# A change to a kernel

A Trainium2 kernel in raw Bass. Each change is traced through the code before it is run; then its result is given, and at the end why.

## The inputs

From the reference program:

~~~python
kernel_name = 'mk_macaron_d1_jaxref_r8_b293f8'
~~~

The reference program's inputs, by name, type and shape:

~~~text
L0_attn_x: float32 [2, 2048, 128]
L0_attn_rope_cos: float32 [508, 4]
L0_attn_rope_sin: float32 [508, 4]
L0_attn_wq: float32 [128, 128]
L0_attn_wk: float32 [128, 128]
L0_attn_wv: float32 [128, 128]
L0_attn_wo: float32 [128, 128]
L0_attn_q_norm_w: float32 [8]
L0_attn_k_norm_w: float32 [8]
L0_ffn_gate_w: float32 [8, 128]
L0_ffn_w_gate: float32 [8, 128, 176]
L0_ffn_w_up: float32 [8, 128, 176]
L0_ffn_w_down: float32 [8, 176, 128]
L0_ffn_sw_gate: float32 [128, 176]
L0_ffn_sw_up: float32 [128, 176]
L0_ffn_sw_down: float32 [176, 128]
L0_ffn_shared_gate_w: float32 [1, 128]
~~~

## The kernel

This version passes the check below. Parts that the changes do not touch are left out, as marked.

~~~python
from contextlib import ExitStack
import concourse.bass as bass
from concourse import mybir
F32 = mybir.dt.float32
F32R = mybir.dt.float32r
BF16 = mybir.dt.bfloat16
ALU = mybir.AluOpType
ACT = mybir.ActivationFunctionType
AX = mybir.AxisListType
P = 128
D = 128
BATCH, SEQ = 2, 2048
T = BATCH * SEQ
NT = T // P
BLK = 512
NB = T // BLK
TPB = BLK // P
BPS = SEQ // BLK
E = 8
I = 176
R = (E + 1) * I
CH = -(-R // P)
TAIL = R - (CH - 1) * P
TAIL_UP = P // 2
assert 0 < TAIL <= TAIL_UP and E * I <= (CH - 1) * P
HEADS, HD = 16, 8
HD1 = HD + 1
BH = BATCH * HEADS
PATCH = 508
KT = SEQ // P
LN_EPS, RMS_EPS = 1e-5, 1e-6
BUFS = 3
PROBS = 4
W_DMAS = (3, 2, 3)
PRIME = 1
PAIRS = [(0, 0), (0, 1), (0, 2), (1, 0), (1, 1), (2, 0)]
KR = len(PAIRS) * HD
MR = 3
# ... lines 39 to 41 left out
def flat(a):
    return a[:] if len(a.shape) == 2 else a[:].rearrange("p c d -> p (c d)")
def prime(eng, *sems):
    for s in sems:
        eng.sem_inc(s, PRIME)
def build(nc, x_in, rope_cos, rope_sin, wq, wk, wv, wo, q_norm_w, k_norm_w, gate_w, w_gate, w_up,
          w_down, sw_gate, sw_up, sw_down, shared_gate_w, c_ident, c_expert_rows, c_block_rows,
          c_dim_rows, c_pair_rows, c_head_mean, c_swap, c_rank, out):
    x_dram = x_in.rearrange("b (n p) d -> p (b n) d", p=P)
# ... lines 51 to 58 stand in the diff
            return ctx.enter_context(nc.sbuf_tensor(name, shape, dt))
        def sem(name):
            return ctx.enter_context(nc.semaphore(name))
        ps = ctx.enter_context(nc.psum_tensor("ps", [P, 8, BLK], F32))
        x = sb("x", [P, NT, D])
        stats = sb("stats", [P, NT, 6])
        xnT = [sb("xnT" + part, [P, T], F32R) for part in ("_hi", "_lo")]
        wgate = [sb("wgate" + part, [P, CH * P], F32R) for part in ("_hi", "_lo")]
        wup = [sb("wup" + part, [P, CH * P], F32R) for part in ("_hi", "_lo")]
        wdown = [sb("wdown" + part, [P, CH, D], F32R) for part in ("_hi", "_lo")]
        ident = sb("ident", [P, P])
        identb = sb("identb", [P, P], BF16)
        expert_rows = sb("expert_rows", [3 * (E + 1), CH * P], BF16)
        block_rows = sb("block_rows", [P, NB, P])
        head_mean = sb("head_mean", [P, HEADS])
# ... lines 74 to 79 left out
        woT = sb("woT", [P, D])
        norm_w = sb("norm_w", [P, 2])
        rope = sb("rope", [P, 2, BLK])
        logits = sb("logits", [P, NT, E + 1])
        combT = sb("combT", [3 * (E + 1), T], BF16)
        v = sb("v", [P, BATCH, HEADS, KT, HD])
        q_head = [sb(f"q_head{i}", [P, SEQ], BF16) for i in range(BUFS)]
        k_head = [sb(f"k_head{i}", [P, SEQ], BF16) for i in range(BUFS)]
        vals = [sb(f"vals{i}", [P, KT, 32]) for i in range(BUFS)]
        with ExitStack() as weights_ctx:
            raw_w = [weights_ctx.enter_context(nc.sbuf_tensor("raw_" + w, [P, CH * P], F32))
                     for w in ("wgate", "wup", "wdown")]
            w_loaded = [sem("ld_" + w) for w in ("wgate", "wup", "wdown")]
            loaded = sem("ld_loaded")
            load_phase(nc, sem, sb, locals())
            norm_phase(nc, sem, "n1", ps, x, stats, xnT, ident, gateT, logits,
                       weights=list(zip(raw_w, (wgate, wup, wdown), w_loaded, W_DMAS)),
                       late=(loaded, 16 * 4))
        routing_phase(nc, sem, "r1", ps, logits, rank, identb, combT)
        expert_phase(nc, sem, "e1", ps, x, xnT, wgate, wup, wdown, expert_rows, combT, ident,
                     stats=stats)
        norm_phase(nc, sem, "n2", ps, x, stats, xnT, ident)
        qk_loaded = [sem(f"qk_loaded{i}") for i in range(BUFS)]
# ... lines 103 to 111 stand in the diff
                     out_dram=out_dram)
def load_phase(nc, sem, sb, g):
    ps, ident, raw_w = g["ps"], g["ident"], g["raw_w"]
    x_loaded = [sem(f"ld_x_loaded{i}") for i in range(4)]
    consts = sem("ld_consts")
    filled = sem("ld_filled")
    turned = sem("ld_turned")
    copied = sem("ld_copied")
    lows = sem("ld_lows")
    with ExitStack() as tmp:
        def tb(name, shape, dt=F32):
            return tmp.enter_context(nc.sbuf_tensor(name, shape, dt))
        raw = tb("ld_raw", [P, 4, D])
        raw_gate = tb("ld_gate", [E + 1, D])
        raw_rope = tb("ld_rope", [P, 2, TPB, HD // 2])
        ropeT = tb("ld_ropeT", [HD // 2, 2, BLK])
        rows32 = tb("ld_rows32", [3 * (E + 1), CH * P])
        dim_rows = tb("ld_dim_rows", [HD, P])
        pair_rows = tb("ld_pair_rows", [HD // 2, 2, P])
        raw_nw = tb("ld_nw", [HD, 2])
        first_turned = P - (PATCH - (TPB - 1) * P)
        block = tmp.enter_context(nc.Block())
        @block.sync
        def _(sp):
# ... lines 136 to 151 left out
            w_loaded, loaded = g["w_loaded"], g["loaded"]
# ... lines 153 to 159 left out
            assert full * P == E * I and (CH - full - 1) * P < I <= (CH - full) * P
# ... lines 161 to 165 left out
            sp.dma_start(g["block_rows"][:], g["c_block_rows"]).then_inc(loaded, 16)
            sp.dma_start(g["head_mean"][:], g["c_head_mean"]).then_inc(loaded, 16)
            sp.dma_start(g["swap"][:], g["c_swap"]).then_inc(loaded, 16)
            sp.dma_start(g["rank"][:], g["c_rank"]).then_inc(loaded, 16)
            sp.wait_ge(consts, 16 * 16)
        @block.gpsimd
        def _(pool):
            for i in range(BUFS):
                pool.memset(g["q_head"][i][:], 0.0)
                pool.memset(g["k_head"][i][:], 1.0)
        @block.scalar
        def _(act):
            n = NT // 4
            for i in range(4):
                act.dma_start(g["x"][:, i * n:(i + 1) * n, :],
                              g["x_dram"][:, i * n:(i + 1) * n, :]).then_inc(x_loaded[i], 16)
        @block.tensor
        def _(pe):
            pe.wait_ge(consts, 16 * 16)
            for i in range(4):
                pe.transpose(ps[:, i, 0:D], raw[:, i, :], ident[:]).then_inc(turned, 1)
            pe.transpose(ps[:, 4, 0:E + 1], raw_gate[:], ident[0:E + 1, 0:E + 1]).then_inc(turned, 1)
            pe.matmul(ps[:, 5, 0:2], dim_rows[:], raw_nw[:], start=True, stop=True).then_inc(turned, 1)
            for i in range(2):
                for n in range(TPB):
                    last = pe.transpose(ps[0:HD // 2, 6 + i, n * P:(n + 1) * P], raw_rope[:, i, n, :], ident[:])
                last.then_inc(turned, 1)
            pe.wait_ge(lows, 4)
            for i in range(2):
                pe.wait_ge(copied, 7 + i)
                pe.matmul(ps[:, i, :], pair_rows[:, i, :], ropeT[:, i, :], start=True, stop=True).then_inc(turned, 1)
        @block.vector
        def _(dve):
# ... lines 199 to 206 left out
            for i in range(BUFS):
                dve.memset(g["vals"][i][:, :, HD:HD1], 1.0)
                dve.memset(g["vals"][i][:, :, HD1:32], 0.0)
            for n in range(NT):
                if n % (NT // 4) == 0:
                    dve.wait_ge(x_loaded[n // (NT // 4)], 16)
                dve.bn_stats(g["stats"][:, n, :], g["x"][:, n, :])
# ... lines 214 to 216 left out
            for parts, made in small:
                dve.tensor_copy(parts[HI][:, 0:made.shape[-1]], made).then_inc(copied, 1)
            dve.tensor_copy(g["woT"][:], ps[:, 3, 0:D]).then_inc(copied, 1)
            dve.tensor_scalar(g["norm_w"][:, 0:1], ps[:, 5, 0:1], float(HD) ** -0.5, None, ALU.mult).then_inc(copied, 1)
            for i in range(2):
                dve.wait_ge(turned, 7 + i)
                dve.tensor_copy(ropeT[:, i, :], ps[0:HD // 2, 6 + i, :]).then_inc(copied, 1)
            dve.wait_ge(copied, 4)
            for parts, made in small:
                n = made.shape[-1]
                dve.tensor_tensor(parts[LO][:, 0:n], made, parts[HI][:, 0:n].bitcast(F32), ALU.subtract).then_inc(lows, 1)
            dve.tensor_copy(g["norm_w"][:, 1:2], ps[:, 5, 1:2])
            dve.tensor_copy(g["identb"][:], ident[:])
# ... lines 230 to 233 left out
def norm_phase(nc, sem, tag, ps, x, stats, xnT, ident, gateT=None, logits=None,
# ... lines 235 to 245 left out
    kept = sem(tag + "_kept")
    TURNED, SCORED, BACK, BANKS = 0, 3, 5, 3
    NE = E + 1
    with ExitStack() as tmp:
        def tb(name, shape):
            return tmp.enter_context(nc.sbuf_tensor(f"{tag}_{name}", shape, F32))
# ... lines 252 to 256 left out
        spread = tb("spread", [P, NT])
# ... lines 258 to 261 left out
        scoresT = tb("scoresT", [NE, 2, BLK])
        block = tmp.enter_context(nc.Block())
        @block.vector
        def _(dve):
            even, odd = stats[:, :, 0:3], stats[:, :, 3:6]
            dve.tensor_tensor(total[:], even[:, :, 1], odd[:, :, 1], ALU.add).then_inc(step, 1)
            dve.tensor_tensor(diff[:], even[:, :, 1], odd[:, :, 1], ALU.subtract).then_inc(step, 1)
            dve.tensor_tensor(within[:], even[:, :, 2], odd[:, :, 2], ALU.add).then_inc(step, 1)
            dve.wait_ge(step, 3)
            dve.scalar_tensor_tensor(between[:], diff[:], 0.25, diff[:], ALU.mult, ALU.mult).then_inc(step, 1)
            dve.tensor_scalar(spread[:], within[:], 1.0 / D, LN_EPS, ALU.mult, ALU.add).then_inc(step, 1)
            dve.tensor_scalar(mean[:], total[:], 0.5, None, ALU.mult).then_inc(step, 1)
            dve.wait_ge(step, 6)
            dve.tensor_tensor(var[:], between[:], spread[:], ALU.add).then_inc(step, 1)
            dve.wait_ge(rooted, 1)
            dve.reciprocal(rstd[:], std[:]).then_inc(step, 1)
            dve.wait_ge(step, 8)
            def low(b):
                dve.wait_ge(rounded, b + 1)
                cols = slice(b * BLK, (b + 1) * BLK)
                dve.tensor_tensor(xnT[LO][:, cols], ps[:, TURNED + b % BANKS, :], xnT[HI][:, cols].bitcast(F32),
                                  ALU.subtract).then_inc(rest, 1)
            for b in range(NB):
                if b >= 2:
                    dve.wait_ge(turned, b - 1)
                for j in range(TPB):
                    n = b * TPB + j
                    last = dve.tensor_scalar(xn[:, b % 2, j, :], x[:, n, :], mean[:, n:n + 1], rstd[:, n:n + 1],
                                             ALU.subtract, ALU.mult)
                last.then_inc(normed, 1)
                if b >= 1:
                    low(b - 1)
            low(NB - 1)
        @block.tensor
        def _(pe):
            def route(b):
                pe.wait_ge(rest, b + 1)
                if b >= 2:
                    pe.wait_ge(scored_kept, b - 1)
                for n, (wp, xp) in enumerate(PASSES):
                    last = pe.matmul(ps[:, SCORED + b % 2, :], gateT[wp][:], xnT[xp][:, b * BLK:(b + 1) * BLK],
                                     start=(n == 0), stop=(n == len(PASSES) - 1))
                last.then_inc(scored, 1)
            def turn_back(b):
                pe.wait_ge(scored_kept, b + 1)
                if b >= 2:
                    pe.wait_ge(kept, b - 1)
                for j in range(TPB):
                    last = pe.transpose(ps[:, BACK + b % 2, j * NE:(j + 1) * NE], scoresT[:, b % 2, j * P:(j + 1) * P],
                                        ident[0:NE, 0:NE])
                last.then_inc(back, 1)
            for b in range(NB + 4):
                if b < NB:
                    pe.wait_ge(normed, b + 1)
                    if b >= BANKS:
                        pe.wait_ge(rest, b - BANKS + 1)
                    for j in range(TPB):
                        last = pe.transpose(ps[:, TURNED + b % BANKS, j * P:(j + 1) * P], xn[:, b % 2, j, :], ident[:])
                    last.then_inc(turned, 1)
                if gateT is not None and 2 <= b < NB + 2:
                    route(b - 2)
                if gateT is not None and b >= 4:
                    turn_back(b - 4)
        @block.scalar
        def _(act):
            act.wait_ge(step, 7)
            act.activation(std[:], var[:], ACT.Sqrt).then_inc(rooted, 1)
            for b in range(NB + 4):
                if b < NB:
                    act.wait_ge(turned, b + 1)
                    act.activation(xnT[HI][:, b * BLK:(b + 1) * BLK], ps[:, TURNED + b % BANKS, :], ACT.Copy).then_inc(rounded, 1)
                if gateT is not None and 2 <= b < NB + 2:
                    n = b - 2
                    act.wait_ge(scored, n + 1)
                    if n >= 2:
                        act.wait_ge(back, n - 1)
                    act.activation(scoresT[:, n % 2, :], ps[0:NE, SCORED + n % 2, :], ACT.Copy).then_inc(scored_kept, 1)
                if 1 <= b < 1 + len(weights):
                    raw, parts, arrived, dmas = weights[b - 1]
                    act.wait_ge(arrived, 16 * dmas)
                    act.activation(flat(parts[HI]), raw[:], ACT.Copy).then_inc(w_rounded, 1)
                if gateT is not None and b >= 4:
                    n = b - 4
                    act.wait_ge(back, n + 1)
                    act.activation(logits[:, n * TPB:(n + 1) * TPB, :],
                                   ps[:, BACK + n % 2, 0:TPB * NE].rearrange("p (n e) -> p n e", e=NE),
                                   ACT.Copy).then_inc(kept, 1)
        @block.gpsimd
        def _(pool):
            for i, (raw, parts, _, _) in enumerate(weights):
                pool.wait_ge(w_rounded, i + 1)
                pool.tensor_tensor(flat(parts[LO]), raw[:], flat(parts[HI]).bitcast(F32), ALU.subtract)
        if late is not None:
            @block.sync
            def _(sp):
                sp.wait_ge(*late)
def routing_phase(nc, sem, tag, ps, logits, rank, identb, combT):
# ... lines 359 to 363 left out
    kept = sem(tag + "_kept")
    NE = E + 1
    with ExitStack() as tmp:
        def tb(name, shape, dt=F32):
            return tmp.enter_context(nc.sbuf_tensor(f"{tag}_{name}", shape, dt))
        ex = tb("ex", [P, NT, E])
        ex9 = tb("ex9", [P, NT, 1])
        prob = tb("prob", [P, NT, E])
# ... lines 372 to 379 left out
        block = tmp.enter_context(nc.Block())
# ... lines 381 to 383 left out
        def _(dve):
# ... lines 385 to 419 left out
        def _(act):
            act.activation(ex9[:], logits[:, :, E:NE], ACT.Exp, scale=-1.0).then_inc(exped, 1)
            act.wait_ge(shifted, 1)
            act.activation(ex[:], ex[:], ACT.Exp).then_inc(exped, 1)
            for b in range(NB):
                act.wait_ge(turned, b + 1)
                act.activation(combT[:, b * BLK:(b + 1) * BLK],
                               ps[0:3 * NE, b % 2, :].bitcast(BF16)[:, 0:BLK], ACT.Copy).then_inc(kept, 1)
        @block.tensor
        def _(pe):
            pe.wait_ge(split, 1)
            for b in range(NB):
                if b >= 2:
                    pe.wait_ge(kept, b - 1)
                for j in range(TPB):
                    last = pe.transpose(ps[0:3 * NE, b % 2, :].bitcast(BF16)[:, j * P:(j + 1) * P],
                                        parts[:, b * TPB + j, :, :].rearrange("p a e -> p (a e)"), identb[:])
                last.then_inc(turned, 1)
def expert_phase(nc, sem, tag, ps, x, xnT, wgate, wup, wdown, expert_rows, combT, ident, stats=None,
# ... lines 439 to 441 left out
    spread = sem(tag + "_spread")
# ... lines 443 to 452 left out
    rows = [P] * (CH - 1) + [TAIL]
# ... lines 454 to 457 left out
    with ExitStack() as tmp:
        def tb(name, shape, dt=F32):
            return tmp.enter_context(nc.sbuf_tensor(f"{tag}_{name}", shape, dt))
# ... lines 461 to 465 left out
        block = tmp.enter_context(nc.Block())
        GATE, UP, SPREAD, Y, YT = 0, 2, 4, 6, 7
# ... lines 468 to 475 left out
        def _(pe):
            def up(blk, par, c):
                n, i, cols = blk * CH + c, (par + c) % 2, slice(c * P, (c + 1) * P)
# ... lines 479 to 486 left out
                pe.matmul(ps[:, SPREAD + i, :], expert_rows[:, cols], combT[:, tokens],
                          start=True, stop=True).then_inc(spread, 1)
            def down(blk, par, c):
                pe.wait_ge(hidden_ready, blk * CH + c + 1)
                if c == 0:
                    pe.wait_ge(summed_kept, blk + PRIME)
# ... lines 493 to 502 left out
            def turn(blk, par, last):
# ... lines 504 to 512 left out
                pe.wait_ge(summed_kept, blk + 1 + PRIME)
                pe.wait_ge(added, blk + PRIME)
# ... lines 515 to 519 left out
        def _(act):
            def gate(blk, par, c):
                i = (par + c) % 2
                act.wait_ge(gated, blk * CH + c + 1)
                act.activation(silu[0:rows[c], i, :], ps[0:rows[c], GATE + i, :], ACT.Silu).then_inc(silued, 1)
            def round_hidden(blk, par, c):
                act.wait_ge(weighted, blk * CH + c + 1)
                act.activation(hidden[HI][0:rows[c], slot[par * CH + c], :], full[0:rows[c], (par + c) % 2, :],
                               ACT.Copy).then_inc(rounded, 1)
            def first():
                gate(0, 0, 0)
                gate(0, 0, 1)
                round_hidden(0, 0, 0)
            def turn(blk, par, last):
                for c in range(1, CH + 1):
                    if c + 1 < CH:
                        gate(blk, par, c + 1)
                    elif not last:
                        gate(blk + 1, 1 - par, c + 1 - CH)
                    if c < CH:
                        round_hidden(blk, par, c)
                    elif not last:
                        round_hidden(blk + 1, 1 - par, 0)
                act.wait_ge(summed, blk + 1)
                act.activation(yT[:], ps[:, Y, :], ACT.Copy).then_inc(summed_kept, 1)
            prime(act, summed_kept)
            over_blocks(act, first, turn)
        @block.vector
        def _(dve):
            def weigh(blk, par, c):
# ... lines 550 to 555 left out
                dve.tensor_tensor(prod[0:rows[c], i, :], silu[0:rows[c], i, :], up, ALU.mult).then_inc(product, 1)
                dve.wait_ge(product, n + 1)
                dve.wait_ge(spread, n + 1)
                if not (isinstance(n, int) and n < 2):
                    dve.wait_ge(hidden_ready, n - 1)
                dve.tensor_tensor(full[0:rows[c], i, :], prod[0:rows[c], i, :], ps[0:rows[c], SPREAD + i, :],
                                  ALU.mult).then_inc(weighted, 1)
# ... lines 563 to 565 left out
            def turn(blk, par, last):
# ... lines 567 to 573 left out
                dve.scalar_tensor_tensor(tiles, ps[:, YT, :], 0.5, tiles, ALU.mult, ALU.add).then_inc(added, 1)
                if stats is not None:
                    dve.wait_ge(added, blk + 1 + PRIME)
# ... lines 577 to 582 left out
        def _(pool):
            with pool.Fori(0, NB // 2) as it:
                for n2 in range(2 * CH):
                    pool.wait_ge(rounded, it * 2 * CH + n2 + 1)
                    r = rows[n2 % CH]
                    pool.tensor_tensor(hidden[LO][0:r, slot[n2], :], full[0:r, n2 % 2, :],
                                       hidden[HI][0:r, slot[n2], :].bitcast(F32), ALU.subtract).then_inc(hidden_ready, 1)
        if out_dram is not None:
            @block.sync
            def _(sp):
                with sp.Fori(0, NB) as blk:
                    sp.wait_ge(added, blk + 1 + PRIME)
                    sp.dma_start(out_dram[:, bass.ds(blk * TPB, TPB), :],
                                 x[:, bass.ds(blk * TPB, TPB), :]).then_inc(stored, 16)
                sp.wait_ge(stored, 16 * NB)
def qkv_phase(nc, sem, ps, xnT, weights, norm_w, head_mean, swap, rope, ident, v, q_rows, k_rows,
# ... lines 599 to 606 left out
    inverted = sem("qk_inverted")
    widened = sem("qk_widened")
    spread = sem("qk_spread")
# ... lines 610 to 620 left out
    ORDER = turned_blocks + [n for n in range(NB) if n not in turned_blocks]
    FIRST_DONE = max(ORDER.index(n) for n in range(BPS))
    assert len(turned_blocks) <= 2
# ... lines 624 to 626 left out
    FACTORS = 2 * TPB * HEADS
    with ExitStack() as tmp:
        def tb(name, shape, dt=F32):
            return tmp.enter_context(nc.sbuf_tensor("qk_" + name, shape, dt))
        eps = tb("eps", [P, 1])
        sq = tb("sq", [P, 2, 2, BLK])
        root = tb("root", [P, FACTORS])
        inv = tb("inv", [P, FACTORS])
        rstd = tb("rstd", [P, 2, 2, BLK])
        qn = tb("qn", [P, 2, 2, BLK])
        left = tb("left", [P, 2, 2, BLK])
        parts = tb("parts", [P, 2, 2, 3, BLK], BF16)
        block = tmp.enter_context(nc.Block())
        @block.tensor
        def _(pe):
            def project(m):
                cols = ORDER[m] * BLK
                for i in range(2):
                    if m >= 2:
                        pe.wait_ge(normed, 2 * (m - 2) + i + 1)
                    for n, (wp, xp) in enumerate(PASSES):
                        last = pe.matmul(ps[:, QK + 2 * (m % 2) + i, :], weights[i][wp][:], xnT[xp][:, cols:cols + BLK],
                                         start=(n == 0), stop=(n == len(PASSES) - 1))
                    last.then_inc(projected, 1)
            def project_v(m):
                if m >= 1:
                    pe.wait_ge(v_kept, m)
                for j in range(TPB):
                    tokens = slice(ORDER[m] * BLK + j * P, ORDER[m] * BLK + (j + 1) * P)
# ... lines 656 to 659 left out
            def mean(m):
                if m >= 1:
                    pe.wait_ge(rooted, m)
                for i in range(2):
                    pe.wait_ge(squared, 2 * m + i + 1)
                    for j in range(TPB):
                        at = (i * TPB + j) * HEADS
                        last = pe.matmul(ps[:, MEAN, at:at + HEADS], sq[:, m % 2, i, j * P:(j + 1) * P], head_mean[:],
                                         start=True, stop=True)
                last.then_inc(meaned, 1)
            def spread_back(m, i):
# ... lines 671 to 677 left out
                last.then_inc(spread, 1)
# ... lines 679 to 687 left out
            for m in range(NB):
                mean(m)
                if m < NB - 1:
# ... lines 691 to 693 left out
                if m < NB - 1:
# ... lines 695 to 697 left out
        @block.scalar
        def _(act):
# ... lines 700 to 702 left out
            def keep_v(m):
                act.wait_ge(v_projected, m + 1)
                b, n = divmod(ORDER[m], BPS)
                act.activation(v[:, b, :, n * TPB:(n + 1) * TPB, :].rearrange("p h t d -> p t h d"),
                               ps[:, V, :].rearrange("p (t h d) -> p t h d", t=TPB, h=HEADS),
# ... lines 708 to 712 left out
            for m in range(NB):
                act.wait_ge(meaned, m + 1)
                if m >= 1:
                    act.wait_ge(inverted, m)
                act.activation(root[:], ps[:, MEAN, 0:FACTORS], ACT.Sqrt, bias=eps[:]).then_inc(rooted, 1)
                if m < NB - 1:
                    square(m + 1, 0)
                act.wait_ge(inverted, m + 1)
                for i in range(2):
                    act.activation(rstd[:, m % 2, i, :].rearrange("p (n d) -> p n d", d=HD),
                                   inv[:, i * TPB * HEADS:(i + 1) * TPB * HEADS].unsqueeze(2).broadcast_to([P, TPB * HEADS, HD]),
                                   ACT.Copy).then_inc(widened, 1)
                if m < NB - 1:
                    square(m + 1, 1)
                for i in range(2):
                    act.wait_ge(spread, 2 * m + i + 1)
                    act.activation(rstd[:, m % 2, i, :], ps[:, BACK[i], :], ACT.Copy).then_inc(spread_kept, 1)
                if m < NB - 1:
# ... lines 731 to 736 left out
        @block.vector
        def _(dve):
# ... lines 739 to 748 left out
            for m in range(NB):
# ... lines 750 to 753 left out
                dve.reciprocal(inv[:], root[:]).then_inc(inverted, 1)
                if m >= 1:
                    split(m - 1)
                for i in range(2):
                    dve.wait_ge(spread_kept, 2 * m + i + 1)
                    dve.scalar_tensor_tensor(qn[:, par, i, :], ps[:, QK + 2 * par + i, :], norm_w[:, i:i + 1],
                                             rstd[:, par, i, :], ALU.mult, ALU.mult).then_inc(normed, 1)
                if m < len(turned_blocks):
                    for i in range(2):
                        dve.wait_ge(normed, 2 * m + i + 1)
                        dve.tensor_tensor(left[:, par, i, :], qn[:, par, i, :], rope[:, 0, :], ALU.mult).then_inc(cosed, 1)
                    for i in range(2):
                        dve.wait_ge(swapped, 2 * m + i + 1)
                        dve.tensor_tensor(rstd[:, par, i, :], ps[:, SWAP, :], rope[:, 1, :], ALU.mult).then_inc(sined, 1)
# ... lines 768 to 772 left out
            split(NB - 1)
        @block.gpsimd
        def _(pool):
            for m in range(NB):
                for i in range(2):
                    pool.wait_ge(part1, 2 * m + i + 1)
                    pool.tensor_tensor(parts[:, m % 2, i, 2, :], left[:, m % 2, i, :], parts[:, m % 2, i, 1, :],
                                       ALU.subtract).then_inc(part2, 1)
        @block.sync
        def _(sp):
            for m in range(NB):
                b, n = divmod(ORDER[m], BPS)
                for i, rows in enumerate((q_rows, k_rows)):
                    sp.wait_ge(part2, 2 * m + i + 1)
                    heads = rows[b * HEADS:(b + 1) * HEADS, :, :, n * BLK:(n + 1) * BLK]
                    sp.dma_start(heads.rearrange("h d j t -> (h d) j t"), parts[:, m % 2, i, :, :]).then_inc(stored[m % 2], 16)
                if m == FIRST_DONE:
                    for i in range(2):
                        sp.wait_ge(stored[i], 16 * 2 * len(range(i, m + 1, 2)))
                    for h in range(BUFS):
                        load_head(sp, q_head[h], k_head[h], q_rows[h], k_rows[h], qk_loaded[h])
LOAD_DMAS = 6
assert PAIRS == [(a, b) for a in range(3) for b in range(3 - a)]
def load_head(sp, q, k, q_rows, k_rows, loaded):
    for part in range(3):
        first = PAIRS.index((part, 0))
        times = 3 - part
        rows = slice(first * HD, (first + times) * HD)
# ... lines 801 to 808 stand in the diff
    TURNS = BH - AHEAD
    assert TURNS % BUFS == 0 and STEPS % BUFS == 1
    max_scored = sem("at_max_scored")
    max_reduced = sem("at_max_reduced")
    max_step = sem("at_max_step")
    max_turned = sem("at_max_turned")
    max_kept = sem("at_max_kept")
    max_placed = sem("at_max_placed")
    scored = sem("at_scored")
    exped = sem("at_exped")
# ... lines 819 to 839 stand in the diff
        def _(pool):
            def place(h, i):
                head = v[:].rearrange("p b h t d -> p (b h) t d")[:, h, :, :]
                pool.tensor_copy(vals[i][:, :, 0:HD], head).then_inc(values_placed, 1)
            for i in range(BUFS):
                place(i, i)
            def replace(h, i):
                pool.wait_ge(weighed, (h + 1) * KT + PRIME)
                place(h + BUFS, i)
            with pool.Fori(0, BH // BUFS - 1) as it:
                for i in range(BUFS):
                    replace(it * BUFS + i, i)
            for h in range((BH // BUFS - 1) * BUFS, BH - BUFS):
                replace(h, h % BUFS)
        @block.sync
        def _(sp):
            def place_maxima(h, i):
                sp.wait_ge(max_kept, h + 1)
                sp.dma_start(q[i][MROW:MROW + MR, :], mrows[:]).then_inc(max_placed, 16)
            def store_sums(h):
# ... lines 860 to 867 stand in the diff
                load_head(sp, q[i], k[i], q_rows[h + BUFS], k_rows[h + BUFS], qk_loaded[i])
                store_sums(h)
            prime(sp, sums_stored)
            for i in range(2):
                sp.wait_ge(qk_stored[i], 16 * NB)
            place_maxima(0, 0)
            with sp.Fori(0, BH // BUFS - 1) as it:
                for i in range(BUFS):
                    turn(it * BUFS + i, i)
            for h in range((BH // BUFS - 1) * BUFS, BH):
                if h < BH - BUFS:
                    turn(h, h % BUFS)
                else:
# ... lines 881 to 887 stand in the diff
                for c in range(CHUNKS):
                    n = h * STEPS + g * CHUNKS + c
                    act.wait_ge(scored, n + 1)
                    act.activation(prob[:, g % PROBS, c, :], ps[:, S + (i + g * CHUNKS + c) % BUFS, :],
                                   ACT.Exp).then_inc(exped, 1)
            def keep_sums(h):
                act.wait_ge(weighed, (h + 1) * KT + PRIME)
                act.wait_ge(sums_stored, 16 * SUM_DMAS * h + PRIME)
                act.activation(sums[:], ps[:, O, :], ACT.Copy).then_inc(sums_kept, 1)
            def keep_maxima(h):
                act.wait_ge(max_turned, h + 1 + PRIME)
                if not (isinstance(h, int) and h == 0):
                    act.wait_ge(max_placed, 16 * h)
                act.activation(mrows[:], ps[0:MR * KT, X, 0:P], ACT.Copy).then_inc(max_kept, 1)
            def turn(h, i, last=False):
                for g in range(1, KT):
                    if not (isinstance(h, int) and h == 0 and g < PROBS):
                        act.wait_ge(weighed, h * KT + max(g - PROBS, -1) + 1 + PRIME)
# ... lines 906 to 908 left out
                if not last:
                    act.wait_ge(weighed, (h + 1) * KT - PROBS + 1 + PRIME)
# ... lines 911 to 918 left out
            turn(BH - 2, (BH - 2) % BUFS)
            turn(BH - 1, (BH - 1) % BUFS, last=True)
        @block.tensor
        def _(pe):
            def maxima(h, i, j):
                n, c = h * STEPS + j, j % CHUNKS
                if not (isinstance(n, int) and n < BUFS):
                    pe.wait_ge(max_reduced, n - BUFS + 1)
                pe.matmul(ps[:, M + (i + j) % BUFS, :], q[i][0:MROW, (j // CHUNKS) * P:(j // CHUNKS + 1) * P],
                          k[i][0:MROW, c * BLK:(c + 1) * BLK], start=True, stop=True).then_inc(max_scored, 1)
            def turn_maxima(h):
                pe.wait_ge(max_step, (h + 1) * VSTEPS)
                pe.matmul(ps[0:MR * KT, X, 0:P], mparts[:].rearrange("p a t -> p (a t)"), identb[:],
                          start=True, stop=True).then_inc(max_turned, 1)
            def scores(h, i, g, c):
                n = h * STEPS + g * CHUNKS + c
                if not (isinstance(n, int) and n < BUFS):
                    pe.wait_ge(exped, n - BUFS + 1)
                pe.matmul(ps[:, S + (i + g * CHUNKS + c) % BUFS, :], k[i][:, g * P:(g + 1) * P],
                          q[i][:, c * BLK:(c + 1) * BLK], start=True, stop=True).then_inc(scored, 1)
            def weigh(h, i, g):
                pe.wait_ge(exped, h * STEPS + (g + 1) * CHUNKS)
                if g == 0:
                    pe.wait_ge(values_placed, h + 1)
                    pe.wait_ge(sums_kept, h + PRIME)
                for c in range(CHUNKS):
                    last = pe.matmul(ps[32 * c:32 * c + 32, O, :], vals[i][:, g, :], prob[:, g % PROBS, c, :],
                                     start=(g == 0), stop=(g == KT - 1), skip_group_check=True)
                last.then_inc(weighed, 1)
            def turn(h, i, loads=None, last=False):
                nxt, far = (i + 1) % BUFS, (i + AHEAD) % BUFS
                for g in range(1, KT + 1):
                    if g == LAG + 1 and loads is not None:
                        pe.wait_ge(qk_loaded[far], 16 * LOAD_DMAS * loads)
                    if g == KT and not last:
                        pe.wait_ge(max_placed, 16 * (h + 2))
                    for c in range(CHUNKS):
                        if g < KT:
# ... lines 957 to 959 left out
                        if g <= LAG and not last:
                            maxima(h + 1, nxt, (KT - LAG + g - 1) * CHUNKS + c)
                        elif g > LAG and loads is not None:
                            maxima(h + AHEAD, far, (g - LAG - 1) * CHUNKS + c)
# ... lines 964 to 967 left out
            for h in range(AHEAD):
                pe.wait_ge(qk_loaded[h], 16 * LOAD_DMAS)
                for j in range(STEPS if h == 0 else (KT - LAG) * CHUNKS):
                    maxima(h, h, j)
                    if h == 1 and j == 3 * CHUNKS:
                        turn_maxima(0)
            pe.wait_ge(max_placed, 16)
            for c in range(CHUNKS):
# ... lines 976 to 979 left out
            turn(BH - 2, (BH - 2) % BUFS)
            turn(BH - 1, (BH - 1) % BUFS, last=True)
        @block.vector
        def _(dve):
            def reduce(h, i, j):
                dve.wait_ge(max_scored, h * STEPS + j + 1)
                dve.tensor_reduce(mx[:, j // CHUNKS, j % CHUNKS:j % CHUNKS + 1], ps[:, M + (i + j) % BUFS, :],
                                  AX.X, ALU.max).then_inc(max_reduced, 1)
            def turn(h, i, last=False):
# ... lines 989 to 992 left out
                dve.tensor_reduce(neg[:], mx[:], AX.X, ALU.max, negate=True).then_inc(max_step, 1)
                dve.wait_ge(max_turned, h + PRIME)
                for step in range(1, VSTEPS):
# ... lines 996 to 999 left out
                    if step == 1:
                        dve.tensor_copy(mparts[:, 0, :], neg[:]).then_inc(max_step, 1)
                    elif step == 2:
                        dve.tensor_tensor(res[:], neg[:], mparts[:, 0, :], ALU.subtract).then_inc(max_step, 1)
                    elif step == 3:
                        dve.tensor_copy(mparts[:, 1, :], res[:]).then_inc(max_step, 1)
                    else:
                        dve.tensor_tensor(mparts[:, 2, :], res[:], mparts[:, 1, :], ALU.subtract).then_inc(max_step, 1)
            for j in range(BETWEEN * (VSTEPS - 1)):
                reduce(0, 0, j)
            with dve.Fori(0, TURNS // BUFS) as it:
                for i in range(BUFS):
# ... lines 1012 to 1060 stand in the diff
                    tiles = x[:, n * TPB:(n + 1) * TPB, :].rearrange("p n d -> p (n d)")
                    dve.tensor_tensor(tiles, ps[:, OUT + n % 2, :], tiles, ALU.add).then_inc(added, 1)
                    dve.wait_ge(added, n + 1)
                    for j in range(n * TPB, (n + 1) * TPB):
# ... lines 1065 to 1076 stand in the diff
                    if n >= 2:
                        pe.wait_ge(added, n - 1)
                    for j in range(TPB):
                        last = pe.matmul(ps[:, OUT + n % 2, j * D:(j + 1) * D], oT[:, n % 2, j * P:(j + 1) * P], woT[:],
                                         start=True, stop=True)
                    last.then_inc(projected, 1)
_INS = ["L0_attn_x", "L0_attn_rope_cos", "L0_attn_rope_sin", "L0_attn_wq", "L0_attn_wk", "L0_attn_wv",
        "L0_attn_wo", "L0_attn_q_norm_w", "L0_attn_k_norm_w", "L0_ffn_gate_w", "L0_ffn_w_gate",
        "L0_ffn_w_up", "L0_ffn_w_down", "L0_ffn_sw_gate", "L0_ffn_sw_up", "L0_ffn_sw_down",
        "L0_ffn_shared_gate_w"]
def _constants():
# ... lines 1088 to 1091 left out
    return {
        "ident": np.eye(P, dtype=np.float32),
        "expert_rows": (expert[:, None] == col[None, :] // I).astype(np.float32),
        "block_rows": np.stack([row[:, None] == (b * HEADS + row[None, :] // HD) * BPS + n
                                for b in range(BATCH) for n in range(BPS)], axis=1).astype(np.float32),
        "dim_rows": (np.arange(HD)[:, None] == row[None, :] % HD).astype(np.float32),
        "pair_rows": np.stack([
            (np.arange(HD // 2)[:, None] == row[None, :] % HD // 2).astype(np.float32),
            (np.arange(HD // 2)[:, None] == row[None, :] % HD // 2) * np.where(row % 2 == 0, -1, 1).astype(np.float32),
        ], axis=1).astype(np.float32),
        "head_mean": (row[:, None] // HD == np.arange(HEADS)[None, :]).astype(np.float32) / HD,
# ... lines 1103 to 1105 left out
def kernel(**inputs):
# ... lines 1107 to 1112 left out
    for name in _INS:
        a = _np.ascontiguousarray(inputs[name])
        arrays[f"in_{name}_dram"] = a
        args.append(nc.dram_tensor(f"in_{name}_dram", a.shape, _mybir.dt.from_np(a.dtype), kind="ExternalInput").ap())
    for name, a in _constants().items():
        arrays[f"const_{name}_dram"] = a
        args.append(nc.dram_tensor(f"const_{name}_dram", a.shape, _mybir.dt.from_np(a.dtype), kind="ExternalInput").ap())
    args.append(nc.dram_tensor("out_0_dram", (BATCH, SEQ, D), F32, kind="ExternalOutput").ap())
# ... lines 1121 to 1123 left out
~~~

## The check

Each version is built for the chip and then run in the instruction-level simulator with its race detector on. The run must end, and the outputs must be finite and agree with the reference within bounds. A version can fail by a data race, a semaphore race, a deadlock, NaN or inf, wrong values, a read of memory that it has not written, or a refusal by the build. The simulator fills memory that was never written with NaN and refuses most reads of bytes that still belong to an earlier tile. The race detector takes semaphore waits and drains, with what follows from them, as order. Queue order serves between TensorE's matmuls and transposes, except in the row-tile case below; on another engine it does not order a compute instruction's write after an earlier compute instruction's read, whatever the distance. It also counts as data races, when nothing orders them, two engines on one PSUM bank and 32-partition quadrant, reads included; two matmuls from different row tiles of one tiling mode into one bank and quadrant; and two Pool instructions in which different Q7 cores both read or both write the same 16 partitions, the cores being counted from each operand's start partition. A wait on an engine's compute instruction covers its earlier compute instructions. Most reads of SBUF or PSUM bytes last written under another tensor's name are refused, padding included.

## Change 1, to the kernel above

~~~diff
--- before.py
+++ after.py
@@ -51,8 +51,7 @@
     out_dram = out.rearrange("b (n p) d -> p (b n) d", p=P)
     q_rows = nc.dram_tensor("q_rows", (BH, HD, 3, SEQ), BF16).ap()
     k_rows = nc.dram_tensor("k_rows", (BH, HD, 3, SEQ), BF16).ap()
-    o_rows = nc.dram_tensor("o_rows", (BH, HD, SEQ), F32).ap()
-    den_rows = nc.dram_tensor("den_rows", (BH, 1, SEQ), F32).ap()
+    sum_rows = nc.dram_tensor("sum_rows", (BH, HD1, SEQ), F32).ap()
     nc.disable_value_cache = True
     with ExitStack() as ctx:
         def sb(name, shape, dt=F32):
@@ -103,9 +102,17 @@
         qk_stored = [sem(f"qk_stored{i}") for i in range(2)]
         qkv_phase(nc, sem, ps, xnT, (wqT, wkT, wvT), norm_w, head_mean, swap, rope, ident, v,
                   q_rows, k_rows, q_head, k_head, qk_loaded, qk_stored)
-        attention_phase(nc, sem, ps, v, identb, q_head, k_head, vals, q_rows, k_rows,
-                        qk_loaded, qk_stored, o_rows, den_rows)
-        output_phase(nc, sem, ps, x, stats, woT, block_rows, o_rows, den_rows)
+        with ExitStack() as sums_ctx:
+            def kept(name, shape, dt=F32):
+                return sums_ctx.enter_context(nc.sbuf_tensor("at_" + name, shape, dt))
+            sums_stored = sem("sums_stored")
+            o_loaded = [sem(f"o_loaded{b}") for b in range(BATCH)]
+            inverted = sem("inverted")
+            o, den, inv = attention_phase(nc, sem, kept, ps, v, identb, q_head, k_head, vals, q_rows,
+                                          k_rows, qk_loaded, qk_stored, sum_rows, sums_stored,
+                                          o_loaded, inverted)
+            output_phase(nc, sem, ps, x, stats, woT, block_rows, sum_rows, sums_stored, o, den, inv,
+                         o_loaded, inverted)
         norm_phase(nc, sem, "n3", ps, x, stats, xnT, ident, gateT, logits)
         routing_phase(nc, sem, "r3", ps, logits, rank, identb, combT)
         expert_phase(nc, sem, "e3", ps, x, xnT, wgate, wup, wdown, expert_rows, combT, ident,
@@ -801,8 +808,16 @@
         same = q_rows[:, part, :].unsqueeze(0).broadcast_to([times, HD, SEQ])
         sp.dma_start(q[rows, :], same).then_inc(loaded, 16)
         sp.dma_start(k[rows, :], k_rows[:, 0:times, :].rearrange("d j t -> j d t")).then_inc(loaded, 16)
-def attention_phase(nc, sem, ps, v, identb, q, k, vals, q_rows, k_rows, qk_loaded, qk_stored,
-                    o_rows, den_rows):
+SUM_DMAS = BPS
+ROWS_OF_BATCH = HEADS * BPS
+def load_sums(sp, b, sum_rows, o, den, loaded):
+    heads = sum_rows[b * HEADS:(b + 1) * HEADS]
+    sp.dma_start(den[b * ROWS_OF_BATCH:(b + 1) * ROWS_OF_BATCH, :],
+                 heads[:, HD, :].rearrange("h (n t) -> h n t", n=BPS)).then_inc(loaded, 16)
+    for n in range(BPS):
+        sp.dma_start(o[:, n, :], heads[:, 0:HD, n * BLK:(n + 1) * BLK]).then_inc(loaded, 16)
+def attention_phase(nc, sem, kept, ps, v, identb, q, k, vals, q_rows, k_rows, qk_loaded, qk_stored,
+                    sum_rows, sums_stored, o_loaded, inverted):
     CHUNKS = SEQ // BLK
     STEPS = KT * CHUNKS
     AHEAD, LAG = 2, 9
@@ -819,21 +834,20 @@
     weighed = sem("at_weighed")
     values_placed = sem("at_values_placed")
     sums_kept = sem("at_sums_kept")
-    sums_stored = sem("at_sums_stored")
-    SUM_DMAS = 2 * CHUNKS
     VSTEPS = 5
     BETWEEN = 2
     TURN_MAXIMA = LAG + 3
     with ExitStack() as tmp:
-        def tb(name, shape, dt=F32):
-            return tmp.enter_context(nc.sbuf_tensor("at_" + name, shape, dt))
-        prob = tb("prob", [P, PROBS, CHUNKS, BLK])
-        mx = tb("mx", [P, KT, CHUNKS])
-        neg = tb("neg", [P, KT])
-        res = tb("res", [P, KT])
-        mparts = tb("mparts", [P, MR, KT], BF16)
-        mrows = tb("mrows", [MR * KT, P], BF16)
-        sums = tb("sums", [P, BLK])
+        mx = kept("mx", [P, KT, CHUNKS])
+        neg = kept("neg", [P, KT])
+        res = kept("res", [P, KT])
+        mparts = kept("mparts", [P, MR, KT], BF16)
+        mrows = kept("mrows", [MR * KT, P], BF16)
+        sums = kept("sums", [P, BLK])
+        o = kept("o", [P, BPS, BLK])
+        den = kept("den", [P, BLK])
+        inv = kept("inv", [P, BLK])
+        prob = tmp.enter_context(nc.sbuf_tensor("at_prob", [P, PROBS, CHUNKS, BLK], F32))
         block = tmp.enter_context(nc.Block())
         S, M, O, X = 0, 3, 6, 7
         @block.gpsimd
@@ -860,8 +874,7 @@
                 sp.wait_ge(sums_kept, h + 1 + PRIME)
                 for c in range(CHUNKS):
                     cols = slice(c * BLK, (c + 1) * BLK)
-                    sp.dma_start(o_rows[h][:, cols], sums[32 * c:32 * c + HD, :]).then_inc(sums_stored, 16)
-                    sp.dma_start(den_rows[h][:, cols], sums[32 * c + HD:32 * c + HD1, :]).then_inc(sums_stored, 16)
+                    sp.dma_start(sum_rows[h][:, cols], sums[32 * c:32 * c + HD1, :]).then_inc(sums_stored, 16)
             def turn(h, i):
                 place_maxima(h + 1, (i + 1) % BUFS)
                 sp.wait_ge(weighed, (h + 1) * KT + PRIME)
@@ -881,7 +894,8 @@
                     if h < BH - 1:
                         place_maxima(h + 1, (h + 1) % BUFS)
                     store_sums(h)
-            sp.wait_ge(sums_stored, 16 * SUM_DMAS * BH + PRIME)
+                if h == BH - 2:
+                    load_sums(sp, 0, sum_rows, o, den, o_loaded[0])
         @block.scalar
         def _(act):
             def exps(h, i, g):
@@ -1012,49 +1026,39 @@
                     turn(it * BUFS + i, i)
             for h in range(TURNS, BH):
                 turn(h, h % BUFS, last=(h == BH - 1))
-def output_phase(nc, sem, ps, x, stats, woT, block_rows, o_rows, den_rows):
-    den_loaded = sem("op_den_loaded")
-    loaded = [sem(f"op_loaded{i}") for i in range(2)]
-    inverted = sem("op_inverted")
+            dve.wait_ge(o_loaded[0], 16 * (1 + BPS))
+            dve.reciprocal(inv[0:ROWS_OF_BATCH, :], den[0:ROWS_OF_BATCH, :]).then_inc(inverted, 1)
+    return o, den, inv
+def output_phase(nc, sem, ps, x, stats, woT, block_rows, sum_rows, sums_stored, o, den, inv, o_loaded,
+                 inverted):
     spread = sem("op_spread")
     divided = sem("op_divided")
     projected = sem("op_projected")
     added = sem("op_added")
     SPREAD, OUT = 0, 2
-    assert BH * BPS == P
     with ExitStack() as tmp:
-        def tb(name, shape):
-            return tmp.enter_context(nc.sbuf_tensor("op_" + name, shape, F32))
-        o = tb("o", [P, NB, BLK])
-        den = tb("den", [P, BLK])
-        inv = tb("inv", [P, BLK])
-        oT = tb("oT", [P, 2, BLK])
+        oT = tmp.enter_context(nc.sbuf_tensor("op_oT", [P, 2, BLK], F32))
+        o_second = tmp.enter_context(nc.sbuf_tensor("op_o_second", [P, BPS, BLK], F32))
         block = tmp.enter_context(nc.Block())
-        def load(eng, blk):
-            b, n = divmod(blk, BPS)
-            eng.dma_start(o[:, blk, :], o_rows[b * HEADS:(b + 1) * HEADS, :, n * BLK:(n + 1) * BLK]).then_inc(loaded[blk % 2], 16)
+        def rows(blk):
+            b = blk // BPS
+            return slice(b * ROWS_OF_BATCH, (b + 1) * ROWS_OF_BATCH)
         @block.sync
         def _(sp):
-            sp.dma_start(den[:], den_rows.rearrange("h a (n t) -> (h a n) t", n=BPS)).then_inc(den_loaded, 16)
-            for blk in range(0, NB, 2):
-                load(sp, blk)
-                sp.wait_ge(loaded[0], 16 * (blk // 2 + 1))
-        @block.scalar
-        def _(act):
-            for blk in range(1, NB, 2):
-                load(act, blk)
-                act.wait_ge(loaded[1], 16 * (blk // 2 + 1))
+            sp.wait_ge(sums_stored, 16 * SUM_DMAS * BH + PRIME)
+            load_sums(sp, 1, sum_rows, o_second, den, o_loaded[1])
         @block.vector
         def _(dve):
-            dve.wait_ge(den_loaded, 16)
-            dve.reciprocal(inv[:], den[:]).then_inc(inverted, 1)
             for blk in range(NB + 1):
+                if blk == BPS:
+                    dve.wait_ge(o_loaded[1], 16 * (1 + BPS))
+                    dve.reciprocal(inv[rows(blk), :], den[rows(blk), :]).then_inc(inverted, 1)
                 if blk < NB:
-                    dve.wait_ge(loaded[blk % 2], 16 * (blk // 2 + 1))
                     dve.wait_ge(spread, blk + 1)
                     if blk >= 2:
                         dve.wait_ge(projected, blk - 1)
-                    dve.tensor_tensor(oT[:, blk % 2, :], o[:, blk, :], ps[:, SPREAD + blk % 2, :], ALU.mult).then_inc(divided, 1)
+                    sums = (o, o_second)[blk // BPS][:, blk % BPS, :]
+                    dve.tensor_tensor(oT[:, blk % 2, :], sums, ps[:, SPREAD + blk % 2, :], ALU.mult).then_inc(divided, 1)
                 if blk >= 1:
                     n = blk - 1
                     dve.wait_ge(projected, n + 1)
@@ -1065,12 +1069,13 @@
                         dve.bn_stats(stats[:, j, :], x[:, j, :])
         @block.tensor
         def _(pe):
-            pe.wait_ge(inverted, 1)
             for blk in range(NB + 1):
                 if blk < NB:
+                    pe.wait_ge(inverted, blk // BPS + 1)
                     if blk >= 2:
                         pe.wait_ge(divided, blk - 1)
-                    pe.matmul(ps[:, SPREAD + blk % 2, :], block_rows[:, blk, :], inv[:], start=True, stop=True).then_inc(spread, 1)
+                    pe.matmul(ps[:, SPREAD + blk % 2, :], block_rows[rows(blk), blk, :], inv[rows(blk), :],
+                              start=True, stop=True).then_inc(spread, 1)
                 if blk >= 1:
                     n = blk - 1
                     pe.wait_ge(divided, n + 1)
~~~

### Trace

**1. Hunks in order.**
- DRAM: `o_rows` and `den_rows` become `sum_rows` (32, 9, 2048).
- Build: `sums_ctx` spans attention and output, with semaphores `sums_stored`, `o_loaded[0..1]` and `inverted`.
- New `SUM_DMAS = BPS` = 4 and `load_sums`, which makes five DMAs per batch.
- Attention allocation: the small buffers plus new `o`, `den` and `inv` come from `kept`. `at_prob` comes last, in `tmp`.
- `store_sums`: one 9-partition DMA per chunk.
- SP tail: the final wait on `sums_stored` goes, and `load_sums(sp, 0, ...)` is issued at h = 30.
- DVE tail: wait on `o_loaded[0]`, then the reciprocal of rows 0:64.
- Output: SP waits and loads batch 1. DVE inverts rows 64:128 at blk 4. PE uses 64-row matmuls. The ACT and SP per-block loads go.

**2. SBUF space, in bytes per partition.** Persistent:
- `x` 16384, `stats` 768, `xnT` 32768
- With R = 1584 and CH = 13, three weight pairs of 13312 = 39936
- `ident` 512, `identb` 256, `expert_rows` 3328, `block_rows` 4096, `head_mean` 64
- `woT` 512, `norm_w` 8, `rope` 4096, `logits` 1152, `combT` 8192
- `v` 16384, `q_head` and `k_head` 24576, `vals` 6144

The sum is 159176. Lines 74 to 79 are left out. Their uses suggest `gateT`, `wqT`, `wkT` and `wvT` as pairs of 512 (4096), `swap` 512, and `rank` of unseen size. That gives 163784 + rank.

Attention adds 256 + 64 + 64 + 96 + 256 + 2048 + 8192 + 2048 + 2048 = 15072 and `prob` 32768, so 211624 + rank. The Trainium skill's SBUF page gives about 208 KiB usable. The margin is about 1,200 bytes less rank. The passing qkv phase already needs about 46084 of temporaries, 209868 + rank, so rank is at most about 3 KiB. A `[P, NT, E]` rank of 1024 still fits. The fit is likely but not proven by printed lines.

**3. Does the moved layout overlay an outstanding DMA?** `qk_parts` is the last qkv temporary, at relative bytes of about 33.8K to 46.1K, and its stores may cross the block end. If allocation follows the stack, `at_prob` now covers about 15.1K to 47.8K. Its first writer is ACT after `scored`. The PE issues scores after `pe.wait_ge(max_placed, 16)`, and SP reaches `place_maxima(0, 0)` only after `sp.wait_ge(qk_stored[i], 16 * NB)`. Every `prob` write therefore follows the stores. The buffers written early (`mx`, `neg`, `res`, `mparts`, `mrows`) lie below 1K, away from `parts`.

**4. Semaphore counts.** There are four stores per head. For h = 0 ACT waits 1, met by `prime(sp, sums_stored)`. For h = 15 it waits 961 and for h = 31 it waits 1985. Before `keep_sums(h)` only the stores of heads 0 to h-1 have been issued, because `store_sums(h)` needs `sums_kept` ≥ h + 2. Each threshold is thus the whole sum issued, so no early partial count can meet it. The output SP wait is 16·4·32 + 1 = 2049, again the full total. `o_loaded[b]` receives 5·16 = 80 and DVE waits 80.

**5. Does `load_sums(sp, 0)` read DRAM before the stores land?** No wait on `sums_stored` stands before it on SP. The tail loop runs h = 27 to 31. At h = 30 it runs `place_maxima(31, ...)`, then `store_sums(30)`, whose wait is `sums_kept` ≥ 32. ACT increments that in `keep_sums(30)`, after `act.wait_ge(sums_stored, 1921)`. 1920 is 30 heads of 64, so heads 0 to 29 have landed. The load reads heads 0 to 15 only, and the stores in flight write heads 30 and 31. The chain closes it.

**6. DMA shapes.** `sum_rows[h][:, cols]` and `sums[32c:32c+9, :]` are both (9, 512). Row 8 is the ones column of `vals`, the denominator. The `den` load takes (16, 4, 512) into 64 partitions, and each `o` load takes (16, 8, 512) into 128. The head pitch is now 9·2048, so h and d no longer merge. The skill's DMA page warns against an SBUF side that steps partitions in later dimensions. The written SBUF operands are plain slices, and `load_head` already fills `q[rows, :]` with 24 partitions from `[times, HD, SEQ]` at zero outer stride, and `k` from an equally unmergeable `j d t`. The form is exercised by the unchanged code, loaded and used.

**7. Removed end wait on SP.** The stores of head 31 may outlive the attention block. Their source `sums` lives in `sums_ctx`, and nothing writes it afterwards. SP then waits 2049 before `load_sums(sp, 1, ...)`, which covers DRAM and closes before `sums_ctx` does. `qk_loaded` already crosses a block border in the same manner.

**8. Deadlock in the DVE tail?** DVE waits for `o_loaded[0]` after `turn(31, last=True)`. SP issues that load after `sums_kept` 32, which needs `weighed` for head 30. DVE's maxima work is already issued by then, and nothing left on PE or ACT waits for the reciprocal.

**9. Output loops.** At blk 0, PE needs `inverted` ≥ 1 (already met) and writes SPREAD bank 0. DVE reads `o[:, 0, :]`, ordered by its earlier wait for 80. At blk 3, `(o, o_second)[0][:, 3, :]` is the last slice of `o`. At blk 4, DVE waits `o_loaded[1]` 80, inverts rows 64:128 and raises `inverted` to 2. PE waits 2 and `divided` ≥ 3, then raises `spread` to 5. DVE needs `projected` ≥ 3, given by PE in trip blk = 3. PE then does n = 3 on `divided` 4, already there. At blk 7 the slice is `o_second[:, 3, :]`, and blk 8 does n = 7 only. No cycle appears.

**10. Rows and values.** `block_rows` has its one at row (b·16 + col//8)·4 + n: 0 to 63 for b = 0 and 64 to 127 for b = 1. `den` row b·64 + h·4 + n matches. Cutting the contraction drops zeros only.

**11. Row tiles.** Blocks 0 to 3 contract on partitions 0:64, blocks 4 to 7 on 64:128. Blk 4 reuses bank 0 after blk 2. `divided` ≥ 3 follows DVE's wait on `spread` 3, so the matmuls from different row tiles are ordered. Blk 5 after blk 3 has `divided` ≥ 4. Blk 3 and blk 4 use different banks.

**12. First writes and names.** `inv` rows 64:128 are never read before blk 4. `o_second` is fully written by four DMAs. The late `den` write and `inv` write touch partitions disjoint from rows 0:64. Both reciprocals start at partition 0 or 64 in SBUF, and the multiply keeps one PSUM input.

**13. Weighing.** No ordering or value fault was found. The riskiest new access is the batch 0 load without its own store wait. ACT's `sums_stored` wait, carried through `sums_kept` 32, closes it. What remains is the tight SBUF sum, with rank unseen, so a refusal for space is the first alternative. The forecast is a pass.

Verdict before the run: it passes the check (chance of passing: 84 in 100).

### Result

The version passed the check.

## Why change 1 passed

A near version read memory that it had not written, or went out of bounds:

~~~text
RuntimeError: Attempt to read data for sbuf tensor qk_parts (id: 103) accessed memory that's potentially conflicting with
  - at_mx (line 843, 
~~~

From that version to this one (the hunks that bear on the fault; 2 others are left out):

~~~diff
--- before.py
+++ after.py
@@ -104,13 +104,12 @@
                   q_rows, k_rows, q_head, k_head, qk_loaded, qk_stored)
         with ExitStack() as sums_ctx:
-            o = sums_ctx.enter_context(nc.sbuf_tensor("o", [P, BPS, BLK], F32))
-            den = sums_ctx.enter_context(nc.sbuf_tensor("den", [P, BLK], F32))
-            inv = sums_ctx.enter_context(nc.sbuf_tensor("inv", [P, BLK], F32))
+            def kept(name, shape, dt=F32):
+                return sums_ctx.enter_context(nc.sbuf_tensor("at_" + name, shape, dt))
             sums_stored = sem("sums_stored")
             o_loaded = [sem(f"o_loaded{b}") for b in range(BATCH)]
             inverted = sem("inverted")
-            attention_phase(nc, sem, ps, v, identb, q_head, k_head, vals, q_rows, k_rows,
-                            qk_loaded, qk_stored, sum_rows, sums_stored, o, den, inv, o_loaded,
-                            inverted)
+            o, den, inv = attention_phase(nc, sem, kept, ps, v, identb, q_head, k_head, vals, q_rows,
+                                          k_rows, qk_loaded, qk_stored, sum_rows, sums_stored,
+                                          o_loaded, inverted)
             output_phase(nc, sem, ps, x, stats, woT, block_rows, sum_rows, sums_stored, o, den, inv,
                          o_loaded, inverted)
@@ -840,13 +839,14 @@
     TURN_MAXIMA = LAG + 3
     with ExitStack() as tmp:
-        def tb(name, shape, dt=F32):
-            return tmp.enter_context(nc.sbuf_tensor("at_" + name, shape, dt))
-        prob = tb("prob", [P, PROBS, CHUNKS, BLK])
-        mx = tb("mx", [P, KT, CHUNKS])
-        neg = tb("neg", [P, KT])
-        res = tb("res", [P, KT])
-        mparts = tb("mparts", [P, MR, KT], BF16)
-        mrows = tb("mrows", [MR * KT, P], BF16)
-        sums = tb("sums", [P, BLK])
+        mx = kept("mx", [P, KT, CHUNKS])
+        neg = kept("neg", [P, KT])
+        res = kept("res", [P, KT])
+        mparts = kept("mparts", [P, MR, KT], BF16)
+        mrows = kept("mrows", [MR * KT, P], BF16)
+        sums = kept("sums", [P, BLK])
+        o = kept("o", [P, BPS, BLK])
+        den = kept("den", [P, BLK])
+        inv = kept("inv", [P, BLK])
+        prob = tmp.enter_context(nc.sbuf_tensor("at_prob", [P, PROBS, CHUNKS, BLK], F32))
         block = tmp.enter_context(nc.Block())
         S, M, O, X = 0, 3, 6, 7
~~~

The weak place is the border between `qkv_phase` and attention. SP may leave the last stores from `parts` in flight. `maxima` waits only for `qk_loaded`, whose loads SP issues at `if m == FIRST_DONE`, before the later stores, so DVE can write `mx` early.

Counted from the phase base, ignoring padding and assuming stack-like allocation, `qk_parts` covers bytes 33796 to 46084. In the near version `o`, `den` and `inv` took 12288 bytes first and `prob` 32768, so `mx` lay at 45056 to 45312, inside it. The message, as far as it is printed, names `qk_parts` and `at_mx`.

Here `kept("mx", ...)` comes first, at 0 to 256, and every kept buffer ends by 15072. Only `at_prob`, 15072 to 47840, covers `parts`. Its first write follows `scored`, hence `pe.wait_ge(max_placed, 16)`, hence `place_maxima(0, 0)`, which SP issues after `sp.wait_ge(qk_stored[i], 16 * NB)`. That is 128 on each of the two semaphores, eight DMAs each.

In the earlier passing kernel `prob` stood first and `mx` at 32768 to 33024, just below `parts`. The deciding rule, taken from the message and the check, is that bytes with a pending read may not pass to another tensor unordered.

On a chip. No chip run of this version is shown, and a pass in the simulator leaves that open.

The trace in hindsight. The forecast was right. Step 3 decided it: it placed `parts`, the kept buffers and `prob`, and closed the overlap with the `qk_stored` wait. Steps 4 and 5 closed the store and load order; recounted, 961, 1921, 1985, 2049 and `sums_kept` 32 hold. Step 2 rested on left-out lines for `rank` and the weight pairs. Its sum, 211624 + rank against about 208 KiB, recounts, and the result settles that the build finds room. The result also settles, for the check, the DMA shapes of step 6 and the row tiles of step 11. Step 13 named the batch 0 load as the riskiest access, while the near run shows that the layout was the more fragile place.

To carry over. When a change adds or reorders allocations after a phase that leaves DMAs in flight, compute which new buffer covers each DMA's source, and check that this buffer's first write follows the wait on that DMA's semaphore.
